# A change to a kernel

A Trainium2 kernel in Tile for eight cores. Each change is traced through the code before it is run; then its result is given, and at the end why.

## The reference

~~~python
import numpy as np
import jax
import jax.numpy as jnp
def _softmax(x, axis=-1):
    return jax.nn.softmax(x, axis=axis)
def _gelu(x):
    return jax.nn.gelu(x, approximate=True)
def _silu(x):
    return jax.nn.silu(x)
def _sigmoid(x):
    return jax.nn.sigmoid(x)
def _layernorm(x, axis=-1, eps=1e-05):
    m = jnp.mean(x, axis=axis, keepdims=True)
    v = jnp.var(x, axis=axis, keepdims=True)
    return (x - m) / jnp.sqrt(v + eps)
def _scatter_add(tgt, idx, src, axis=0):
    return tgt.at[idx].add(src)
def _segment_sum(src, seg, n):
    return jax.ops.segment_sum(src, seg, n)
kernel_name = 'mk_prb_d1_jaxref_r8_384e9b'
def setup_float32(seed: int=0):
    np.random.seed(seed)
    _w = jnp.asarray
    def _L0_attn_setup():
        import math
        import jax, jax.numpy as jnp
        import numpy as np
        B, N, D = (4, 512, 128)
        H, M = (16, 64)
        HD = D // H
        EPS = 1e-06
        def favor_features(data, proj):
            hd = data.shape[-1]
            m = proj.shape[0]
            dn = data / math.sqrt(hd)
            norm_sq = 0.5 * jnp.sum(dn * dn, axis=-1, keepdims=True)
            comb = jnp.einsum('bhnd,md->bhnm', dn, proj) - norm_sq
            comb = comb - jnp.max(comb, axis=-1, keepdims=True)
            return jnp.exp(comb) / math.sqrt(m) + EPS
        key = jax.random.key(0)
        ks = jax.random.split(key, 6)
        x = jax.random.normal(ks[0], (B, N, D), dtype=jnp.float32)
        qkv_w = jax.random.normal(ks[1], (3 * D, D), dtype=jnp.float32) * (1.0 / math.sqrt(D))
        qkv_b = jnp.zeros((3 * D,), dtype=jnp.float32)
        proj_w = jax.random.normal(ks[2], (D, D), dtype=jnp.float32) * (1.0 / math.sqrt(D))
        proj_b = jnp.zeros((D,), dtype=jnp.float32)
        pm = jax.random.normal(ks[3], (M, HD), dtype=jnp.float32)
        pm = pm / jnp.linalg.norm(pm, axis=-1, keepdims=True)
        return {'x': x, 'qkv_w': qkv_w, 'qkv_b': qkv_b, 'proj_w': proj_w, 'proj_b': proj_b, 'projection_matrix': pm}
    _L0_attn_in = _L0_attn_setup()
    def _L0_ffn_setup():
        import jax, jax.numpy as jnp
        import numpy as np
        E = 8
        D = 128
        H = 256
        TOP_K = 2
        key = jax.random.key(0)
        k_x, k_g, k_w1, k_w2 = jax.random.split(key, 4)
        B, S = (4, 256)
        inp = {'input': jax.random.normal(k_x, (B, S, D), dtype=jnp.float32), 'Wg': jax.random.normal(k_g, (D, E), dtype=jnp.float32) * 0.02, 'W1': jax.random.normal(k_w1, (E, D, H), dtype=jnp.float32) * 0.02, 'b1': jnp.zeros((E, H), dtype=jnp.float32), 'W2': jax.random.normal(k_w2, (E, H, D), dtype=jnp.float32) * 0.02, 'b2': jnp.zeros((E, D), dtype=jnp.float32)}
        return inp
    _L0_ffn_in = _L0_ffn_setup()
    _d = {'L0_attn_x': _L0_attn_in['x'], 'L0_attn_qkv_w': _L0_attn_in['qkv_w'], 'L0_attn_qkv_b': _L0_attn_in['qkv_b'], 'L0_attn_proj_w': _L0_attn_in['proj_w'], 'L0_attn_proj_b': _L0_attn_in['proj_b'], 'L0_attn_projection_matrix': _L0_attn_in['projection_matrix'], 'L0_ffn_Wg': _L0_ffn_in['Wg'], 'L0_ffn_W1': _L0_ffn_in['W1'], 'L0_ffn_b1': _L0_ffn_in['b1'], 'L0_ffn_W2': _L0_ffn_in['W2'], 'L0_ffn_b2': _L0_ffn_in['b2']}
    _x0 = _d['L0_attn_x']
    _d['L0_attn_x'] = jax.random.normal(jax.random.fold_in(jax.random.key(0), 1), (8, 1024, 128), dtype=_x0.dtype)
    del _x0
    return _d
def reference_float32(L0_attn_x, L0_attn_qkv_w, L0_attn_qkv_b, L0_attn_proj_w, L0_attn_proj_b, L0_attn_projection_matrix, L0_ffn_Wg, L0_ffn_W1, L0_ffn_b1, L0_ffn_W2, L0_ffn_b2):
    def _L0_attn_ref(x, qkv_w, qkv_b, proj_w, proj_b, projection_matrix):
        import math
        import jax, jax.numpy as jnp
        import numpy as np
        B, N, D = (4, 512, 128)
        H, M = (16, 64)
        HD = D // H
        EPS = 1e-06
        def favor_features(data, proj):
            hd = data.shape[-1]
            m = proj.shape[0]
            dn = data / math.sqrt(hd)
            norm_sq = 0.5 * jnp.sum(dn * dn, axis=-1, keepdims=True)
            comb = jnp.einsum('bhnd,md->bhnm', dn, proj) - norm_sq
            comb = comb - jnp.max(comb, axis=-1, keepdims=True)
            return jnp.exp(comb) / math.sqrt(m) + EPS
        b, n, d = x.shape
        qkv = x @ qkv_w.T + qkv_b
        qkv = qkv.reshape(b, n, 3, H, HD)
        qkv = jnp.transpose(qkv, (2, 0, 3, 1, 4))
        q, k, v = (qkv[0], qkv[1], qkv[2])
        q_p = favor_features(q, projection_matrix)
        k_p = favor_features(k, projection_matrix)
        kv = jnp.einsum('bhnm,bhnv->bhmv', k_p, v)
        out = jnp.einsum('bhnm,bhmv->bhnv', q_p, kv)
        k_sum = jnp.sum(k_p, axis=2)
        normalizer = jnp.einsum('bhnm,bhm->bhn', q_p, k_sum)[..., None]
        out = out / (normalizer + EPS)
        out = jnp.transpose(out, (0, 2, 1, 3)).reshape(b, n, d)
        return out @ proj_w.T + proj_b
    def _L0_ffn_ref(input, Wg, W1, b1, W2, b2):
        import jax, jax.numpy as jnp
        import numpy as np
        E = 8
        D = 128
        H = 256
        TOP_K = 2
        logits = jnp.einsum('bsd,de->bse', input, Wg)
        probs = jax.nn.softmax(logits, axis=-1)
        top_vals, top_idx = jax.lax.top_k(probs, TOP_K)
        top_vals = top_vals / jnp.sum(top_vals, axis=-1, keepdims=True)
        onehot = jax.nn.one_hot(top_idx, E, dtype=input.dtype)
        mask = jnp.sum(onehot, axis=2)
        scores = jnp.sum(onehot * top_vals[..., None], axis=2)
        xm = input[None] * jnp.moveaxis(mask, -1, 0)[..., None]
        h = jnp.einsum('ebsd,edh->ebsh', xm, W1) + b1[:, None, None, :]
        h = jax.nn.relu(h)
        y = jnp.einsum('ebsh,ehd->ebsd', h, W2) + b2[:, None, None, :]
        out = jnp.sum(y * jnp.moveaxis(scores, -1, 0)[..., None], axis=0)
        return out
    x = L0_attn_x
    xn = _layernorm(x, axis=-1)
    x = x + _L0_attn_ref(xn, L0_attn_qkv_w, L0_attn_qkv_b, L0_attn_proj_w, L0_attn_proj_b, L0_attn_projection_matrix) + _L0_ffn_ref(xn, L0_ffn_Wg, L0_ffn_W1, L0_ffn_b1, L0_ffn_W2, L0_ffn_b2)
    return x
_drawn_inputs = setup_float32
def setup_float32(seed=0):
    import zlib
    import numpy as np
    out = dict(_drawn_inputs(seed))
    spreads = {'L0_attn_qkv_b': (0.0, 0.1),
     'L0_attn_proj_b': (0.0, 0.1),
     'L0_ffn_b1': (0.0, 0.538),
     'L0_ffn_b2': (0.0, 0.1)}
    factors = {'L0_attn_projection_matrix': 8.0}
    for name, (base, spread) in spreads.items():
        noise = np.random.default_rng([zlib.crc32(name.encode()), seed]).standard_normal(out[name].shape)
        drawn = base * np.exp(spread * noise) if base else spread * noise
        out[name] = jnp.asarray(drawn.astype(out[name].dtype))
    for name, factor in factors.items():
        out[name] = (out[name] * factor).astype(out[name].dtype)
    return out
def setup_inputs():
    return {k: jnp.asarray(v).astype(jnp.bfloat16) for k, v in setup_float32(0).items()}
def reference(**inputs):
    out = reference_float32(**{k: v.astype(jnp.float32) for k, v in inputs.items()})
    return jax.tree.map(lambda v: v.astype(jnp.bfloat16), out)
~~~

## The kernel

This version passes the check below. Lines that stand in the diff are not repeated here, as marked.

~~~python
import math
import ml_dtypes
import numpy as np
from concourse import bass, mybir
from concourse.libnrt import PhysicalAddress, get_dma_mask_from_physical, logical_to_physical_core_id
BF = mybir.dt.bfloat16
F32 = mybir.dt.float32
ALU = mybir.AluOpType
ACT = mybir.ActivationFunctionType
AX = mybir.AxisListType
PSUM = bass.MemoryType.PSUM
# ... lines 12 to 18 stand in the diff
def _constants():
# ... lines 20 to 48 stand in the diff
        at[k] = (n, n + v.shape[1])
        n += v.shape[1]
        parts.append(v)
    return at, np.concatenate(parts, 1).astype(ml_dtypes.bfloat16)
def kernel(tc, ins, outs):
    nc = tc.nc
    out = outs[0]
# ... lines 56 to 207 stand in the diff
        d8 = wp.tile([128, T, 8], F32, name="d8")
        nc.vector.tensor_tensor(out=d8[:], in0=lg[:], in1=top[:, :, 0:1].broadcast_to([128, T, 8]), op=ALU.subtract)
        e8 = wp.tile([128, T, 8], F32, name="e8")
        nc.scalar.activation(out=e8[:], in_=d8[:], func=ACT.Exp)
        k8 = wp.tile([128, T, 8], F32, name="k8")
        nc.vector.tensor_tensor(out=k8[:], in0=lg[:], in1=top[:, :, 1:2].broadcast_to([128, T, 8]), op=ALU.is_ge)
        nc.vector.tensor_tensor(out=k8[:], in0=k8[:], in1=e8[:], op=ALU.mult)
        z8 = wp.tile([128, T], F32, name="z8")
        nc.vector.tensor_reduce(out=z8[:], in_=k8[:], op=ALU.add, axis=AX.X)
        nc.vector.reciprocal(out=z8[:], in_=z8[:])
        s8 = wp.tile([128, T, 8], BF, name="s8")
        nc.vector.tensor_tensor(out=s8[:], in0=k8[:], in1=z8[:].unsqueeze(2).broadcast_to([128, T, 8]), op=ALU.mult)
        sT_ps = psm.tile([64, 128], BF, name="sT_ps", tag="m")
        nc.tensor.transpose(sT_ps[:], s8[:].rearrange("p t e -> p (t e)"), ident)
# ... lines 222 to 266 stand in the diff
                    stop=True,
# ... lines 268 to 385 stand in the diff
            for arm in tc.SwitchCoreId([mybir.EngineType.Pool, mybir.EngineType.SP]):
                rank = arm.logical % 8
                base = arm.logical - rank
                n4 = arm.node_id_4
                me = arm.pa.phys
                dst = logical_to_physical_core_id(base, n4, trn_type="TRN2")
                pa = PhysicalAddress.from_phys(dst)
                if not rank:
                    cc.wait_entry_barrier(synchronizes=[every[:]])
                for k, (t0, n) in enumerate(CHUNKS):
                    fs = slice(t0 * 128, (t0 + n) * 128)
                    if rank:
                        cc.remote_dma(
                            every[:, rank, fs], y[:].rearrange("p t d -> p (t d)")[:, fs], remote_sem=cc.sems[k],
                            pid=pa.pnc, routing_id=pa.rid, dma_engine_mask=get_dma_mask_from_physical(me, dst),
                        )
                    else:
                        total = 0
                        for r in range(1, 8):
                            ph = logical_to_physical_core_id(base + r, n4, trn_type="TRN2")
                            total += bin(get_dma_mask_from_physical(ph, dst)).count("1")
                        cc.wait_inc(cc.sems[k], total, acquire=[every[:, :, fs]])
                        nc.sync.dma_start(out=ov[:, 0, fs], in_=y[:].rearrange("p t d -> p (t d)")[:, fs])
                        nc.sync.dma_start(out=ov[:, 1:8, fs], in_=every[:, 1:8, fs])
~~~

## The check

Each version is built for the chip and then run in the instruction-level simulator with its race detector on. The run must end, and the outputs must be finite and agree with the reference within bounds. A version can fail by a data race, a semaphore race, a deadlock, NaN or inf, wrong values, a read of memory that it has not written, or a refusal by the build. The simulator fills memory that was never written with NaN and refuses most reads of bytes that still belong to an earlier tile. Tile gives a tile its slot at its first write; tiles of one tag take their slots in the order in which the code first writes them, while other ready work may be reordered; a deadlock over slots is found when the kernel is built.

## Change 1, to the kernel above

~~~diff
--- before.py
+++ after.py
@@ -12,7 +12,8 @@
 T = 8
 EPS = 1e-6
 LN_EPS = 1e-5
-ACT_EXPERTS = (0, 1, 2, 3)
+ACT_EXPERTS = (0, 1, 2, 3, 4, 5)
+DVE_EXPERTS = (6, 7)
 CHUNKS = ((0, 4), (4, 4))
 def input_shard_spec():
     return {"L0_attn_x": (("core_a", "core_b", "hbm"), None, None)}
@@ -20,29 +21,19 @@
     p = np.arange(128)
     cols = {}
     cols["ident"] = np.eye(128)
+    blk = np.zeros((128, 16))
+    blk[p, p // 8] = 1.0
+    cols["pmask"] = blk
     cols["neg"] = -np.eye(128)
-    m = np.eye(128)
-    m[127, :] = -1.0
-    m[:, 127] = 0.0
-    cols["center"] = m
-    blk = np.zeros((128, 8))
-    blk[p, (p // 8) % 8] = 1.0
-    cols["pmask"] = blk
-    ind = np.zeros((128, 4, 128))
-    for q in range(0, 128, 8):
-        jj = (q % 64) // 8
-        ind[q, jj // 2, (jj % 2) * 64 : (jj % 2) * 64 + 64] = -1.0
-    cols["ind"] = ind.reshape(128, 512)
-    pair = np.zeros((128, 16))
-    for hh in range(2):
-        pair[hh * 64 : hh * 64 + 64, hh * 8 : hh * 8 + 8] = 1.0
-    cols["pair"] = pair
+    ind = np.zeros((128, 2, 128))
+    for h in range(16):
+        a = (h % 4) // 2
+        ind[8 * h, a, (h % 2) * 64 : (h % 2) * 64 + 64] = -1.0
+    cols["ind"] = ind.reshape(128, 256)
     tm = np.zeros((128, 8))
     tm[np.arange(64), np.arange(64) // 8] = 1.0
     cols["tmask"] = tm
-    one = np.zeros((128, 128))
-    one[0, 127] = 1.0
-    cols["row127"] = one
+    cols["tie"] = np.tile((np.arange(8) * -1e-6)[None, :], (128, 8))
     at, parts = {}, []
     n = 0
     for k, v in cols.items():
@@ -56,152 +47,140 @@
     x_in = ins["L0_attn_x"]
     at, cval = _constants()
     cdram = nc.inline_tensor(cval, name="consts_bf16")
-    tie = np.tile((np.arange(8) * -1e-6).astype(np.float32)[None, :], (128, 8))
-    tdram = nc.inline_tensor(tie.astype(np.float32), name="consts_tie")
     sdram = nc.dram_tensor("scores_bounce", [64, 128], BF)
+    W1, Wg = ins["L0_ffn_W1"], ins["L0_ffn_Wg"]
     with (
         tc.tile_pool(name="const", bufs=1) as cp,
         tc.tile_pool(name="work", bufs=1) as wp,
         tc.tile_pool(name="fpool", bufs=3) as fp,
         tc.tile_pool(name="small", bufs=4) as sp,
-        tc.tile_pool(name="ps_sc", bufs=2, space=PSUM) as psc,
-        tc.tile_pool(name="ps_h", bufs=2, space=PSUM) as psh,
+        tc.tile_pool(name="ps_big", bufs=1, space=PSUM) as psb,
         tc.tile_pool(name="ps_kv", bufs=1, space=PSUM) as pskv,
         tc.tile_pool(name="ps_m", bufs=1, space=PSUM) as psm,
     ):
         nc.scalar.preload_act_table_set("natural_log_exp_and_others")
         x = wp.tile([128, T, 128], BF, name="x")
         xv = x_in[0, :, :].rearrange("(p t) d -> p t d", t=T)
-        nc.sync.dma_start(out=x[:, 0:4, :], in_=xv[:, 0:4, :])
-        nc.sync.dma_start(out=x[:, 4:8, :], in_=xv[:, 4:8, :])
+        for h in range(2):
+            nc.sync.dma_start(out=x[:, 4 * h : 4 * h + 4, :], in_=xv[:, 4 * h : 4 * h + 4, :])
         C = cp.tile([128, cval.shape[1]], BF, name="C")
         nc.scalar.dma_start(out=C[:], in_=cdram[:, :])
         cc_ = lambda k: C[:, at[k][0] : at[k][1]]
-        wq = cp.tile([128, 3, 128], BF, name="wq")
-        nc.scalar.dma_start(out=wq[:], in_=ins["L0_attn_qkv_w"][:, :].rearrange("(c o) d -> o c d", o=128))
-        bq = cp.tile([128, 3], BF, name="bq")
-        nc.scalar.dma_start(out=bq[:], in_=ins["L0_attn_qkv_b"][:].rearrange("(c o) -> o c", o=128))
         pm = cp.tile([64, 8], BF, name="pm")
         nc.scalar.dma_start(out=pm[:], in_=ins["L0_attn_projection_matrix"][:, :])
-        tiec = cp.tile([128, 64], F32, name="tiec")
-        nc.sync.dma_start(out=tiec[:], in_=tdram[:, :])
+        wq = cp.tile([128, 3, 128], BF, name="wq")
+        nc.sync.dma_start(out=wq[:], in_=ins["L0_attn_qkv_w"][:, :].rearrange("(c o) d -> o c d", o=128))
+        bq = cp.tile([128, 3], BF, name="bq")
+        nc.sync.dma_start(out=bq[:], in_=ins["L0_attn_qkv_b"][:].rearrange("(c o) -> o c", o=128))
+        wgraw = cp.tile([128, 2, 8], BF, name="wgraw")
+        nc.sync.dma_start(out=wgraw[:, 0, :], in_=Wg[:, :])
+        nc.sync.dma_start(out=wgraw[:, 1, :], in_=Wg[127:128, :].broadcast_to([128, 8]))
         w1raw = cp.tile([128, 8, 256], BF, name="w1raw")
-        nc.sync.dma_start(out=w1raw[:], in_=ins["L0_ffn_W1"][:, :, :].rearrange("e d h -> d e h"))
-        wgraw = cp.tile([128, 8], BF, name="wgraw")
-        nc.sync.dma_start(out=wgraw[:], in_=ins["L0_ffn_Wg"][:, :])
-        b1r = cp.tile([1, 2048], BF, name="b1r")
-        nc.sync.dma_start(out=b1r[:], in_=ins["L0_ffn_b1"][:, :].flatten().rearrange("(o n) -> o n", o=1))
+        nc.sync.dma_start(out=w1raw[:], in_=W1[:, :, :].rearrange("e d h -> d e h"))
+        w1last = cp.tile([128, 8, 256], BF, name="w1last")
+        nc.sync.dma_start(
+            out=w1last[:], in_=W1[:, 127:128, :].rearrange("e d h -> d e h").broadcast_to([128, 8, 256])
+        )
+        wp_raw = cp.tile([128, 128], BF, name="wp_raw")
+        nc.sync.dma_start(out=wp_raw[:], in_=ins["L0_attn_proj_w"][:, :])
         w2 = cp.tile([128, 16, 128], BF, name="w2")
-        nc.gpsimd.dma_start(out=w2[:], in_=ins["L0_ffn_W2"][:, :, :].rearrange("e (c h) d -> h (e c) d", h=128))
-        wp_raw = cp.tile([128, 128], BF, name="wp_raw")
-        nc.gpsimd.dma_start(out=wp_raw[:], in_=ins["L0_attn_proj_w"][:, :])
+        nc.sync.dma_start(out=w2[:], in_=ins["L0_ffn_W2"][:, :, :].rearrange("e (c h) d -> h (e c) d", h=128))
         b2rep = cp.tile([64, 128], BF, name="b2rep")
         for t in range(T):
-            nc.gpsimd.dma_start(out=b2rep[t * 8 : t * 8 + 8, :], in_=ins["L0_ffn_b2"][:, :])
+            nc.sync.dma_start(out=b2rep[t * 8 : t * 8 + 8, :], in_=ins["L0_ffn_b2"][:, :])
         b2blk = cp.tile([65, T, 128], BF, name="b2blk")
-        pb = cp.tile([1, 128], BF, name="pb")
-        nc.gpsimd.dma_start(out=pb[:], in_=ins["L0_attn_proj_b"][:].rearrange("(o n) -> o n", o=1))
+        nc.sync.dma_start(
+            out=b2blk[64:65, :, :], in_=ins["L0_attn_proj_b"][:].unsqueeze(0).unsqueeze(0).broadcast_to([1, T, 128])
+        )
         ident = cc_("ident")
-        mhalf = cp.tile([128, T], F32, name="mhalf")
-        nc.gpsimd.memset(mhalf[:], -0.5)
-        kvblk = cp.tile([128, 8, 32], BF, name="kvblk")
-        nc.gpsimd.memset(kvblk[:], 0.0)
-        denblk = cp.tile([128, 8, 32], BF, name="denblk")
-        nc.gpsimd.memset(denblk[:], 0.0)
-        vaug = cp.tile([128, T, 8, 17], BF, name="vaug")
-        nc.gpsimd.memset(vaug[:], 1.0)
+        eps_t = cp.tile([128, 1], F32, name="eps_t")
+        nc.gpsimd.memset(eps_t[:], LN_EPS)
+        xn = wp.tile([128, T, 128], BF, name="xn")
+        nc.gpsimd.memset(xn[:, :, 127:128], 1.0)
         ones = cp.tile([128, 128], BF, name="ones")
         nc.gpsimd.memset(ones[:], 1.0)
+        vaug = cp.tile([128, T, 16, 9], BF, name="vaug")
+        nc.gpsimd.memset(vaug[:, :, :, 8:9], 1.0)
+        sT = cp.tile([65, 128], BF, name="sT")
+        nc.gpsimd.memset(sT[64:65, :], 1.0)
+        kvq = cp.tile([128, 8, 18], BF, name="kvq")
+        nc.gpsimd.memset(kvq[:], 0.0)
         qm = cp.tile([128, T, 16, 8], BF, name="qm")
         nc.gpsimd.memset(qm[:], 0.0)
-        sT = cp.tile([65, 128], BF, name="sT")
-        nc.gpsimd.memset(sT[64:65, :], 1.0)
-        xn = wp.tile([128, T, 128], BF, name="xn")
+        big = psb.tile([128, 6, 512], F32, name="big")
+        pmr = cp.tile([64, 16, 8], BF, name="pmr")
+        nc.vector.tensor_copy(pmr[:], pm[:].unsqueeze(1).broadcast_to([64, 16, 8]))
+        pm_ps = big[:, 5, 0:64]
+        nc.tensor.matmul(pm_ps, lhsT=pmr[:].rearrange("m r d -> m (r d)"), rhs=ident[0:64, 0:64], start=True, stop=True)
+        pmt = cp.tile([128, 64], BF, name="pmt")
+        nc.scalar.copy(pmt[:], pm_ps)
+        pm2 = cp.tile([128, 16, 64], BF, name="pm2")
+        nc.gpsimd.tensor_tensor(
+            out=pm2[:],
+            in0=pmt[:].unsqueeze(1).broadcast_to([128, 16, 64]),
+            in1=cc_("pmask").unsqueeze(2).broadcast_to([128, 16, 64]),
+            op=ALU.mult,
+        )
+        wqs = cp.tile([128, 3, 128], BF, name="wqs")
+        nc.vector.tensor_tensor(
+            out=wqs[:, :, 0:127], in0=wq[:, :, 0:127], in1=wq[:, :, 127:128].broadcast_to([128, 3, 127]), op=ALU.subtract
+        )
+        nc.vector.tensor_copy(wqs[:, :, 127], bq[:])
+        wT_ps = big[:, 4, :].bitcast(BF).rearrange("p (c o) -> p c o", o=128)
+        for c in range(3):
+            nc.tensor.transpose(wT_ps[:, c, :], wqs[:, c, :], ident)
+        wT = cp.tile([128, 4, 128], BF, name="wT")
+        nc.scalar.copy(wT[:, 0:3, :], wT_ps[:, 0:3, :])
         st = wp.tile([128, T, 6], F32, name="st")
         mv = wp.tile([128, T, 2], F32, name="mv")
         rstd = wp.tile([128, T], F32, name="rstd")
         nmr = wp.tile([128, T], F32, name="nmr")
+        xT = wp.tile([128, T, 128], BF, name="xT")
         for h in range(2):
             for t in range(h * 4, h * 4 + 4):
                 nc.vector.bn_stats(out=st[:, t, :], in_=x[:, t, :])
+            for t in range(h * 4, h * 4 + 4):
                 nc.vector.bn_aggr(out=mv[:, t, :], in_=st[:, t, :])
             sl = slice(h * 4, h * 4 + 4)
-            nc.gpsimd.tensor_scalar(out=rstd[:, sl], in0=mv[:, sl, 1], scalar1=LN_EPS, scalar2=None, op0=ALU.add)
-            nc.gpsimd.tensor_tensor(out=rstd[:, sl], in0=rstd[:, sl], in1=mhalf[:, sl], op=ALU.pow)
+            nc.scalar.activation(out=rstd[:, sl], in_=mv[:, sl, 1], func=ACT.Ln, bias=eps_t[:])
+            nc.scalar.activation(out=rstd[:, sl], in_=rstd[:, sl], func=ACT.Exp, scale=-0.5)
             nc.vector.scalar_tensor_tensor(
                 out=nmr[:, sl], in0=mv[:, sl, 0], scalar=-1.0, in1=rstd[:, sl], op0=ALU.mult, op1=ALU.mult
             )
+            xT_ps = big[:, h, :].bitcast(BF)[:, 0:512].rearrange("p (t n) -> p t n", n=128)
             for t in range(h * 4, h * 4 + 4):
-                if t % 2 == 0:
+                if t % 2 == 1:
                     nc.scalar.activation(
-                        out=xn[:, t, :], in_=x[:, t, :], func=ACT.Identity, scale=rstd[:, t : t + 1], bias=nmr[:, t : t + 1]
+                        out=xn[:, t, 0:127], in_=x[:, t, 0:127], func=ACT.Identity, scale=rstd[:, t : t + 1], bias=nmr[:, t : t + 1]
                     )
                 else:
                     nc.vector.tensor_scalar(
-                        out=xn[:, t, :], in0=x[:, t, :], scalar1=rstd[:, t : t + 1], scalar2=nmr[:, t : t + 1],
+                        out=xn[:, t, 0:127], in0=x[:, t, 0:127], scalar1=rstd[:, t : t + 1], scalar2=nmr[:, t : t + 1],
                         op0=ALU.mult, op1=ALU.add,
                     )
-            nc.gpsimd.memset(xn[:, sl, 127:128], 1.0)
-        wqs = cp.tile([128, 3, 128], BF, name="wqs")
-        for c in range(3):
-            nc.vector.tensor_scalar(
-                out=wqs[:, c, :], in0=wq[:, c, :], scalar1=wq[:, c, 127:128], scalar2=None, op0=ALU.subtract
-            )
-            nc.vector.tensor_copy(wqs[:, c, 127:128], bq[:, c : c + 1])
-        wT_ps = psm.tile([128, 4, 128], BF, name="wT_ps", tag="m")
-        for c in range(3):
-            nc.tensor.transpose(wT_ps[:, c, :], wqs[:, c, :], ident)
-        nc.tensor.transpose(wT_ps[:, 3, :], wp_raw[:], ident)
-        wT = cp.tile([128, 4, 128], BF, name="wT")
-        nc.vector.tensor_copy(wT[:], wT_ps[:])
-        pmr = cp.tile([64, 16, 8], BF, name="pmr")
-        nc.vector.tensor_copy(pmr[:], pm[:].unsqueeze(1).broadcast_to([64, 16, 8]))
-        pm_ps = psm.tile([128, 64], F32, name="pm_ps", tag="m")
-        nc.tensor.matmul(pm_ps[:], lhsT=pmr[:].rearrange("m r d -> m (r d)"), rhs=ident[0:64, 0:64], start=True, stop=True)
-        pmt = cp.tile([128, 64], BF, name="pmt")
-        nc.vector.tensor_copy(pmt[:], pm_ps[:])
-        pm2 = cp.tile([128, 8, 64], BF, name="pm2")
-        nc.vector.tensor_tensor(
-            out=pm2[:],
-            in0=pmt[:].unsqueeze(1).broadcast_to([128, 8, 64]),
-            in1=cc_("pmask").unsqueeze(2).broadcast_to([128, 8, 64]),
-            op=ALU.mult,
-        )
-        xT_ps = psc.tile([128, T, 128], BF, name="xT_ps", tag="sc")
-        for t in range(T):
-            nc.tensor.transpose(xT_ps[:, t, :], xn[:, t, :], ident)
-        xT = wp.tile([128, T, 128], BF, name="xT")
-        nc.vector.tensor_copy(xT[:, 0:4, :], xT_ps[:, 0:4, :])
-        nc.scalar.copy(xT[:, 4:8, :], xT_ps[:, 4:8, :])
+                nc.tensor.transpose(xT_ps[:, t % 4, :], xn[:, t, :], ident)
+            if h:
+                nc.scalar.copy(xT[:, sl, :], xT_ps)
+            else:
+                nc.vector.tensor_copy(xT[:, sl, :], xT_ps)
         xTf = xT[:].rearrange("d t n -> d (t n)")
-        kT_ps = psc.tile([128, 1024], F32, name="kT_ps", tag="sc")
+        wg = cp.tile([128, 2, 8], BF, name="wg")
+        wg32 = cp.tile([128, 8], F32, name="wg32")
+        nc.gpsimd.tensor_tensor(out=wg32[:], in0=wgraw[:, 0, :], in1=wgraw[:, 1, :], op=ALU.subtract)
+        nc.gpsimd.tensor_copy(wg[:, 0, :], wg32[:])
+        nc.gpsimd.tensor_tensor(out=wg[:, 1, :], in0=wg32[:], in1=wg[:, 0, :], op=ALU.subtract)
+        lg_ps = psm.tile([128, T, 8], F32, name="lg_ps", tag="m")
+        kT = wp.tile([128, 1024], BF, name="kT")
+        qT = wp.tile([128, 1024], BF, name="qT")
         for h in range(2):
             hs = slice(h * 512, h * 512 + 512)
-            nc.tensor.matmul(kT_ps[:, hs], lhsT=wT[:, 1, :], rhs=xTf[:, hs], start=True, stop=True)
-        kT = wp.tile([128, 1024], BF, name="kT")
-        nc.scalar.copy(kT[:, 0:512], kT_ps[:, 0:512])
-        nc.vector.tensor_copy(kT[:, 512:1024], kT_ps[:, 512:1024])
-        qT_ps = psc.tile([128, 1024], F32, name="qT_ps", tag="sc")
-        for h in range(2):
-            hs = slice(h * 512, h * 512 + 512)
-            nc.tensor.matmul(qT_ps[:, hs], lhsT=wT[:, 0, :], rhs=xTf[:, hs], start=True, stop=True)
-        qT = wp.tile([128, 1024], BF, name="qT")
-        nc.scalar.copy(qT[:], qT_ps[:])
-        v_ps = psc.tile([128, T, 128], F32, name="v_ps", tag="sc")
-        for t in range(T):
-            nc.tensor.matmul(v_ps[:, t, :], lhsT=xT[:, t, :], rhs=wT[:, 2, :], start=True, stop=True)
-        nc.scalar.copy(vaug[:, :, :, 0:16], v_ps[:].rearrange("p t (c u) -> p t c u", u=16))
-        wg_ps = psh.tile([128, 8], F32, name="wg_ps", tag="h")
-        nc.tensor.matmul(wg_ps[:], lhsT=cc_("center"), rhs=wgraw[:], start=True, stop=True)
-        wg = cp.tile([128, 2, 8], BF, name="wg")
-        nc.vector.tensor_copy(wg[:, 0, :], wg_ps[:])
-        nc.vector.tensor_tensor(out=wg[:, 1, :], in0=wg_ps[:], in1=wg[:, 0, :], op=ALU.subtract)
-        lg_ps = psh.tile([128, T, 8], F32, name="lg_ps", tag="h")
-        for t in range(T):
-            nc.tensor.matmul(lg_ps[:, t, :], lhsT=xT[:, t, :], rhs=wg[:, 0, :], start=True, stop=False)
-            nc.tensor.matmul(lg_ps[:, t, :], lhsT=xT[:, t, :], rhs=wg[:, 1, :], start=False, stop=True)
+            nc.tensor.matmul(big[:, 2 + h, :], lhsT=wT[:, 1, :], rhs=xTf[:, hs], start=True, stop=True)
+            for t in range(h * 4, h * 4 + 4):
+                nc.tensor.matmul(lg_ps[:, t, :], lhsT=xT[:, t, :], rhs=wg[:, 0, :], start=True, stop=False)
+                nc.tensor.matmul(lg_ps[:, t, :], lhsT=xT[:, t, :], rhs=wg[:, 1, :], start=False, stop=True)
+            nc.scalar.copy(kT[:, hs], big[:, 2 + h, :])
         lg = wp.tile([128, T, 8], F32, name="lg")
-        nc.vector.tensor_tensor(out=lg[:], in0=lg_ps[:], in1=tiec[:].rearrange("p (t e) -> p t e", e=8), op=ALU.add)
+        nc.vector.tensor_tensor(out=lg[:], in0=lg_ps[:], in1=cc_("tie").rearrange("p (t e) -> p t e", e=8), op=ALU.add)
         top = wp.tile([128, T, 8], F32, name="top")
         for t in range(T):
             nc.vector.max(out=top[:, t, :], in_=lg[:, t, :])
@@ -222,45 +201,41 @@
         nc.vector.tensor_copy(sT[0:64, :], sT_ps[:])
         nc.sync.dma_start(out=sdram[:, :], in_=sT[0:64, :])
         sB = wp.tile([128, T, 8, 128], BF, name="sB")
-        nc.sync.dma_start(
-            out=sB[:].rearrange("p t e n -> p (t e n)"),
-            in_=sdram[:, :].flatten().unsqueeze(0).broadcast_to([128, 8192]),
+        for h in range(4):
+            nc.sync.dma_start(
+                out=sB[:, 2 * h : 2 * h + 2, :, :].rearrange("p t e n -> p (t e n)"),
+                in_=sdram[16 * h : 16 * h + 16, :].flatten().unsqueeze(0).broadcast_to([128, 2048]),
+            )
+        for t in range(T):
+            nc.tensor.matmul(
+                big[:, 4 + t // 4, (t % 4) * 128 : (t % 4) * 128 + 128], lhsT=xT[:, t, :], rhs=wT[:, 2, :], start=True, stop=True
+            )
+        nc.scalar.copy(
+            vaug[:, :, :, 0:8].rearrange("p t h u -> p (t h) u"), big[:, 4:6, :].rearrange("p b (x u) -> p (b x) u", u=8)
         )
         w1 = cp.tile([128, 8, 256], BF, name="w1")
-        w1f = w1[:].rearrange("d e h -> d (e h)")
-        for i in range(4):
-            wps = psh.tile([128, 512], F32, name="wps", tag="h")
-            cs = slice(i * 512, i * 512 + 512)
-            nc.tensor.matmul(
-                wps[:], lhsT=cc_("center"), rhs=w1raw[:].rearrange("d e h -> d (e h)")[:, cs], start=True, stop=False
-            )
-            nc.tensor.matmul(wps[:], lhsT=cc_("row127")[0:1, :], rhs=b1r[:, cs], start=False, stop=True)
-            nc.scalar.copy(w1f[:, cs], wps[:])
+        nc.gpsimd.tensor_tensor(out=w1[:], in0=w1raw[:], in1=w1last[:], op=ALU.subtract)
+        nc.sync.dma_start(out=w1[127:128, :, :], in_=ins["L0_ffn_b1"][:, :].unsqueeze(0))
         nc.gpsimd.tensor_tensor(
             out=b2blk[0:64, :, :],
             in0=b2rep[:].unsqueeze(1).broadcast_to([64, T, 128]),
             in1=cc_("tmask")[0:64, :].unsqueeze(2).broadcast_to([64, T, 128]),
             op=ALU.mult,
         )
-        nc.gpsimd.dma_start(out=b2blk[64:65, :, :], in_=ins["L0_attn_proj_b"][:].unsqueeze(0).unsqueeze(0).broadcast_to([1, T, 128]))
         SC = 1.0 / math.sqrt(8.0)
-        kv_ps = pskv.tile([128, 2, 8, 17], F32, name="kv_ps")
-        for t in range(T):
-            nc.tensor.matmul(
-                kv_ps[:, 1, :, :], lhsT=ones[:], rhs=vaug[:, t, :, :], start=(t == 0), stop=False, skip_group_check=True
-            )
+        kv_ps = pskv.tile([128, 2, 144], F32, name="kv_ps", tag="kv")
         pm2f = pm2[:].rearrange("p j m -> p (j m)")
         for t in range(T):
             ts_ = slice(t * 128, t * 128 + 128)
-            ps = psc.tile([128, 16, 64], F32, name="ps_k", tag="sc")
+            b = 2 * (t % 3)
+            ps = big[:, b : b + 2, :].rearrange("p f (h m) -> p (f h) m", m=64)
             for f in range(2):
-                r = slice(64 * f, 64 * f + 64)
-                nc.tensor.matmul(ps[:, 8 * f : 8 * f + 8, :], lhsT=kT[r, ts_], rhs=pm2f[r, :], start=True, stop=False, skip_group_check=True)
+                nc.tensor.matmul(big[:, b + f, :], lhsT=kT[:, ts_], rhs=pm2f[:, 512 * f : 512 * f + 512], start=True, stop=False, skip_group_check=True)
             km = sp.tile([128, 16], BF, name="km")
-            nc.vector.tensor_reduce(out=km[:], in_=ps[:], op=ALU.max, axis=AX.X)
+            nc.vector.tensor_reduce(out=km[:], in_=ps, op=ALU.max, axis=AX.X)
             for f in range(2):
                 nc.tensor.matmul(
-                    ps[:, 8 * f : 8 * f + 8, :],
+                    big[:, b + f, :],
                     lhsT=cc_("neg"),
                     rhs=km[:, 8 * f : 8 * f + 8].unsqueeze(2).broadcast_to([128, 8, 64]),
                     start=False,
@@ -268,118 +243,179 @@
                     skip_group_check=True,
                 )
             F = fp.tile([128, 8, 128], BF, name="F")
-            nc.scalar.activation(out=F[:].rearrange("p c u -> p (c u)"), in_=ps[:].rearrange("p h m -> p (h m)"), func=ACT.Exp, scale=SC)
+            nc.scalar.activation(out=F[:].rearrange("p c u -> p (c u)"), in_=big[:, b : b + 2, :].rearrange("p f n -> p (f n)"), func=ACT.Exp, scale=SC)
             for c in range(8):
                 nc.tensor.matmul(
-                    kv_ps[:, 0, c, :], lhsT=F[:, c, :], rhs=vaug[:, t, c, :], start=False, stop=(t == T - 1), skip_group_check=True
+                    kv_ps[:, 0, 18 * c : 18 * c + 18], lhsT=F[:, c, :],
+                    rhs=vaug[:, t, 2 * c : 2 * c + 2, :].rearrange("p h u -> p (h u)"),
+                    start=(t == 0), stop=(t == T - 1), skip_group_check=True,
                 )
-        vs = wp.tile([128, 8, 17], F32, name="vs")
-        nc.vector.tensor_scalar(out=vs[:], in0=kv_ps[:, 1, :, :], scalar1=8.0 * EPS, scalar2=None, op0=ALU.mult)
-        kvs = wp.tile([128, 8, 17], F32, name="kvs")
-        nc.vector.tensor_tensor(out=kvs[:], in0=kv_ps[:, 0, :, :], in1=vs[:], op=ALU.add)
-        pair = cc_("pair")
-        for ce in range(2):
-            nc.vector.tensor_tensor(
-                out=kvblk[:, ce::2, ce * 16 : ce * 16 + 16],
-                in0=kvs[:, ce::2, 0:16],
-                in1=pair.unsqueeze(1).broadcast_to([128, 4, 16]),
-                op=ALU.mult,
+            nc.tensor.matmul(
+                kv_ps[:, 1, :], lhsT=ones[:], rhs=vaug[:, t, :, :].rearrange("p h u -> p (h u)"),
+                start=(t == 0), stop=(t == T - 1), skip_group_check=True,
             )
-            nc.vector.tensor_tensor(
-                out=denblk[:, ce::2, ce * 16 : ce * 16 + 16],
-                in0=kvs[:, ce::2, 16:17].broadcast_to([128, 4, 16]),
-                in1=pair.unsqueeze(1).broadcast_to([128, 4, 16]),
-                op=ALU.mult,
-            )
-        cs_ps = psm.tile([128, 2], F32, name="cs_ps", tag="m")
-        for c in range(8):
-            j = c // 2
-            jr = slice(32 * j, 32 * j + 32)
-            for n, blk in ((0, kvblk), (1, denblk)):
-                nc.tensor.matmul(cs_ps[jr, n : n + 1], lhsT=blk[:, c, :], rhs=ones[:, 0:1], start=(c % 2 == 0), stop=(c % 2 == 1), skip_group_check=True, tile_position=(0, 32 * j))
-        csb = wp.tile([128, 2], F32, name="csb")
-        nc.vector.tensor_scalar(out=csb[:, 0:1], in0=cs_ps[:, 0:1], scalar1=8.0 * EPS, scalar2=None, op0=ALU.mult)
+            if t == 1:
+                for h in range(2):
+                    hs = slice(h * 512, h * 512 + 512)
+                    nc.tensor.matmul(big[:, 4 + h, :], lhsT=wT[:, 0, :], rhs=xTf[:, hs], start=True, stop=True)
+                    nc.scalar.copy(qT[:, hs], big[:, 4 + h, :])
+                wp_ps = psm.tile([128, 128], BF, name="wp_ps", tag="m")
+                nc.tensor.transpose(wp_ps[:], wp_raw[:], ident)
+                nc.scalar.copy(wT[:, 3, :], wp_ps[:])
+        vs = wp.tile([128, 144], F32, name="vs")
+        nc.vector.tensor_scalar(out=vs[:], in0=kv_ps[:, 1, :], scalar1=8.0 * EPS, scalar2=None, op0=ALU.mult)
+        for hh in range(2):
+            r = slice(64 * hh, 64 * hh + 64)
+            v3 = lambda a: a.rearrange("p (c u) -> p c u", u=18)[r, :, 9 * hh : 9 * hh + 9]
+            nc.vector.tensor_tensor(out=kvq[r, :, 9 * hh : 9 * hh + 9], in0=v3(kv_ps[:, 0, :]), in1=v3(vs[:]), op=ALU.add)
+        c8 = wp.tile([128, 144], BF, name="c8")
         nc.vector.tensor_scalar(
-            out=csb[:, 1:2], in0=cs_ps[:, 1:2], scalar1=8.0 * EPS, scalar2=64.0 * EPS, op0=ALU.mult, op1=ALU.add
-        )
-        qmT = wp.tile([128, T, 128], BF, name="qmT")
-        for g in range(2):
-            for t in range(4 * g, 4 * g + 4):
-                ts_ = slice(t * 128, t * 128 + 128)
-                ps = psc.tile([128, 16, 64], F32, name="ps_q", tag="sc")
-                for f in range(2):
-                    r = slice(64 * f, 64 * f + 64)
-                    nc.tensor.matmul(ps[:, 8 * f : 8 * f + 8, :], lhsT=qT[r, ts_], rhs=pm2f[r, :], start=True, stop=True)
-                nc.vector.tensor_reduce(out=qm[:, t, :, 0], in_=ps[:], op=ALU.max, axis=AX.X)
-            qm_ps = psm.tile([128, 4, 128], BF, name="qm_ps", tag="m")
-            for t in range(4):
-                nc.tensor.transpose(qm_ps[:, t, :], qm[:, 4 * g + t, :, :].rearrange("p h d -> p (h d)"), ident)
-            nc.vector.tensor_copy(qmT[:, 4 * g : 4 * g + 4, :], qm_ps[:])
-        qmTf = qmT[:].rearrange("p t n -> p (t n)")
-        ind = cc_("ind").rearrange("p (c u) -> p c u", c=4)
+            out=c8[:], in0=kvq[:].rearrange("p c u -> p (c u)"), scalar1=8.0 * EPS, scalar2=None, op0=ALU.mult
+        )
         xs = {}
         for e in ACT_EXPERTS:
             xs[e] = wp.tile([128, T, 128], BF, name=f"xs{e}")
-            nc.gpsimd.tensor_tensor(out=xs[e][:], in0=xT[:], in1=sB[:, :, e, :], op=ALU.mult)
-        Eq = wp.tile([128, 4, 2, 1024], BF, name="Eq")
+        for g in range(2):
+            for e in ACT_EXPERTS:
+                s4 = slice(4 * g, 4 * g + 4)
+                nc.gpsimd.tensor_tensor(out=xs[e][:, s4, :], in0=xT[:, s4, :], in1=sB[:, s4, e, :], op=ALU.mult)
+        Eq = wp.tile([128, 8, 1024], BF, name="Eq")
         hT = wp.tile([128, 16, 1024], BF, name="hT")
-        attnT = wp.tile([128, 1024], BF, name="attnT")
+        attnT = wp.tile([128, T, 128], BF, name="attnT")
         y = wp.tile([128, T, 128], BF, name="y")
-        for g in range(2):
+        po = {}
+        def chunk(g, e, c2, bank):
             gs = slice(512 * g, 512 * g + 512)
-            for cq in range(4):
-                ps = psc.tile([128, 2, 512], F32, name="ps_e", tag="sc")
-                for f in range(2):
-                    r = slice(64 * f, 64 * f + 64)
-                    nc.tensor.matmul(ps[:, f, :], lhsT=pm2f[r, cq * 128 : cq * 128 + 128], rhs=qT[r, gs], start=True, stop=False)
-                for f in range(2):
-                    r = slice(64 * f, 64 * f + 64)
-                    nc.tensor.matmul(ps[:, f, :], lhsT=ind[r, cq, :], rhs=qmTf[r, gs], start=False, stop=True)
-                nc.scalar.activation(out=Eq[:, cq, :, gs], in_=ps[:], func=ACT.Exp, scale=SC)
-            nd = psc.tile([128, 2, 512], F32, name="nd", tag="sc")
-            for n, blk in ((1, denblk), (0, kvblk)):
-                for s_ in range(2):
-                    for j in range(4):
-                        c = 2 * j + s_
-                        f, cq = c // 4, c % 4
-                        nc.tensor.matmul(
-                            nd[32 * j : 32 * j + 32, n, :], lhsT=blk[:, c, :], rhs=Eq[:, cq, f, gs], start=(s_ == 0), stop=(s_ == 1),
-                            tile_position=(0, 32 * j), skip_group_check=True,
-                        )
-            ln = sp.tile([128, 512], F32, name="ln", bufs=2)
-            nc.scalar.activation(out=ln[:], in_=nd[:, 1, :], func=ACT.Ln, bias=csb[:, 1:2])
-            rd = sp.tile([128, 512], F32, name="rd", bufs=2)
-            nc.scalar.activation(out=rd[:], in_=ln[:], func=ACT.Exp, scale=-1.0)
-            nc.vector.scalar_tensor_tensor(
-                out=attnT[:, gs], in0=nd[:, 0, :], scalar=csb[:, 0:1], in1=rd[:], op0=ALU.add, op1=ALU.mult
-            )
-            for i in range(16):
-                e, c2 = i // 2, i % 2
-                e = (e // 2) + 4 * (e % 2)
-                ch = 2 * e + c2
-                hp = psh.tile([128, 512], F32, name="hp", tag="h")
-                rhs = xs[e][:].rearrange("d t n -> d (t n)") if e in xs else xTf
-                nc.tensor.matmul(hp[:], lhsT=w1[:, e, c2 * 128 : c2 * 128 + 128], rhs=rhs[:, gs], start=True, stop=True)
-                if e in xs:
-                    nc.scalar.activation(out=hT[:, ch, gs], in_=hp[:], func=ACT.Relu)
-                else:
-                    nc.vector.scalar_tensor_tensor(
-                        out=hT[:, ch, gs].rearrange("h (t n) -> h t n", n=128),
-                        in0=hp[:].rearrange("h (t n) -> h t n", n=128),
-                        scalar=0.0,
-                        in1=sB[:, 4 * g : 4 * g + 4, e, :],
-                        op0=ALU.max,
-                        op1=ALU.mult,
-                    )
-            po = psm.tile([128, 4, 128], F32, name="po", tag="m")
+            ch = 2 * e + c2
+            rhs = xs[e][:].rearrange("d t n -> d (t n)") if e in xs else xTf
+            nc.tensor.matmul(big[:, bank, :], lhsT=w1[:, e, c2 * 128 : c2 * 128 + 128], rhs=rhs[:, gs], start=True, stop=True)
+            if e in xs:
+                nc.scalar.activation(out=hT[:, ch, gs], in_=big[:, bank, :], func=ACT.Relu)
+            else:
+                nc.vector.scalar_tensor_tensor(
+                    out=hT[:, ch, gs].rearrange("h (t n) -> h t n", n=128),
+                    in0=big[:, bank, :].rearrange("h (t n) -> h t n", n=128),
+                    scalar=0.0,
+                    in1=sB[:, 4 * g : 4 * g + 4, e, :],
+                    op0=ALU.max,
+                    op1=ALU.mult,
+                )
+        def down(g, e, c2):
+            ch = 2 * e + c2
             for tl in range(4):
                 t = 4 * g + tl
                 ts_ = slice(t * 128, t * 128 + 128)
-                nc.tensor.matmul(po[:, tl, :], lhsT=sT[:], rhs=b2blk[:, t, :], start=True, stop=False)
-                nc.tensor.matmul(po[:, tl, :], lhsT=attnT[:, ts_], rhs=wT[:, 3, :], start=False, stop=False)
-                for ch in range(16):
-                    nc.tensor.matmul(po[:, tl, :], lhsT=hT[:, ch, ts_], rhs=w2[:, ch, :], start=False, stop=(ch == 15))
-            nc.vector.tensor_tensor(out=y[:, 4 * g : 4 * g + 4, :], in0=po[:], in1=x[:, 4 * g : 4 * g + 4, :], op=ALU.add)
+                nc.tensor.matmul(po[g][:, tl, :], lhsT=hT[:, ch, ts_], rhs=w2[:, ch, :], start=False, stop=False, skip_group_check=True)
+        def start_po(g):
+            for tl in range(4):
+                nc.tensor.matmul(po[g][:, tl, :], lhsT=sT[:], rhs=b2blk[:, 4 * g + tl, :], start=True, stop=False, skip_group_check=True)
+        po0 = pskv.tile([128, 4, 128], F32, name="po0", tag="kv")
+        po[0] = po0
+        qmT = wp.tile([128, T, 128], BF, name="qmT")
+        work = [(e, c2) for e in ACT_EXPERTS for c2 in range(2)]
+        pend = []
+        nb = 0
+        for t in range(T):
+            ts_ = slice(t * 128, t * 128 + 128)
+            b = 2 * (t % 2)
+            ps = big[:, b : b + 2, :].rearrange("p f (h m) -> p (f h) m", m=64)
+            for f in range(2):
+                nc.tensor.matmul(big[:, b + f, :], lhsT=qT[:, ts_], rhs=pm2f[:, 512 * f : 512 * f + 512], start=True, stop=True)
+            nc.vector.tensor_reduce(out=qm[:, t, :, 0], in_=ps, op=ALU.max, axis=AX.X)
+            if t % 2 == 1:
+                p2 = slice(t - 1, t + 1)
+                qm_ps = psm.tile([128, 2, 128], BF, name="qm_ps", tag="m")
+                for i in range(2):
+                    nc.tensor.transpose(qm_ps[:, i, :], qm[:, t - 1 + i, :, :].rearrange("p h d -> p (h d)"), ident)
+                nc.vector.tensor_copy(qmT[:, p2, :], qm_ps[:])
+            if t == 0:
+                start_po(0)
+            for _ in range(2 if t % 2 else 1):
+                e, c2 = work.pop(0)
+                chunk(0, e, c2, 4 + nb % 2)
+                nb += 1
+                pend.append((e, c2))
+                if len(pend) > 1:
+                    down(0, *pend.pop(0))
+        down(0, *pend.pop(0))
+        qmTf = qmT[:].rearrange("p t n -> p (t n)")
+        ind = cc_("ind").rearrange("p (a u) -> p a u", a=2)
+        for e in DVE_EXPERTS:
+            for c2 in range(2):
+                chunk(0, e, c2, 4 + nb % 2)
+                nb += 1
+        for p in range(4):
+            pr = slice(256 * p, 256 * p + 256)
+            for a in range(2):
+                hc = slice(256 * a, 256 * a + 256)
+                for q in range(4):
+                    r = slice(32 * q, 32 * q + 32)
+                    c = 2 * q + a
+                    nc.tensor.matmul(
+                        big[:, q, hc], lhsT=pm2f[r, 128 * c : 128 * c + 128], rhs=qT[r, pr], start=True, stop=False,
+                        tile_position=(32 * q, 0), skip_group_check=True,
+                    )
+                for q in range(4):
+                    r = slice(32 * q, 32 * q + 32)
+                    nc.tensor.matmul(
+                        big[:, q, hc], lhsT=ind[r, a, :], rhs=qmTf[r, pr], start=False, stop=True,
+                        tile_position=(32 * q, 0), skip_group_check=True,
+                    )
+                nc.scalar.activation(
+                    out=Eq[:].rearrange("p (q a) n -> p a q n", a=2)[:, a, :, pr], in_=big[:, 0:4, hc], func=ACT.Exp, scale=SC
+                )
+            nd = psm.tile([128, 2, 144], F32, name="nd", tag="m")
+            for i in range(2):
+                t = 2 * p + i
+                ts_ = slice(128 * t, 128 * t + 128)
+                nc.tensor.matmul(nd[:, i, :], lhsT=ones[:], rhs=c8[:], start=True, stop=False, skip_group_check=True)
+                for c in range(8):
+                    nc.tensor.matmul(
+                        nd[:, i, 18 * c : 18 * c + 18], lhsT=Eq[:, c, ts_], rhs=kvq[:, c, :], start=False, stop=True, skip_group_check=True
+                    )
+            ndv = nd[:].rearrange("p i (h u) -> p i h u", u=9)
+            rd = sp.tile([128, 2, 16], F32, name="rd")
+            nc.vector.tensor_scalar(out=rd[:], in0=ndv[:, :, :, 8], scalar1=64.0 * EPS, scalar2=None, op0=ALU.add)
+            nc.vector.reciprocal(out=rd[:], in_=rd[:])
+            at_ = sp.tile([128, 2, 16, 8], BF, name="at_")
+            nc.vector.tensor_tensor(
+                out=at_[:], in0=ndv[:, :, :, 0:8], in1=rd[:].unsqueeze(3).broadcast_to([128, 2, 16, 8]), op=ALU.mult
+            )
+            aT_ps = psm.tile([128, 2, 128], BF, name="aT_ps", tag="m")
+            for i in range(2):
+                nc.tensor.transpose(aT_ps[:, i, :], at_[:, i, :, :].rearrange("p h u -> p (h u)"), ident)
+            nc.vector.tensor_copy(attnT[:, 2 * p : 2 * p + 2, :], aT_ps[:])
+            if p == 1:
+                for e in DVE_EXPERTS:
+                    for c2 in range(2):
+                        down(0, e, c2)
+                for tl in range(4):
+                    nc.tensor.matmul(po[0][:, tl, :], lhsT=attnT[:, tl, :], rhs=wT[:, 3, :], start=False, stop=True, skip_group_check=True)
+                nc.vector.tensor_tensor(out=y[:, 0:4, :], in0=po[0][:], in1=x[:, 0:4, :], op=ALU.add)
+        po1 = pskv.tile([128, 4, 128], F32, name="po1", tag="kv")
+        po[1] = po1
+        start_po(1)
+        order = []
+        for e in range(6):
+            for c2 in range(2):
+                order.append((e, c2))
+                if len(order) % 4 == 1:
+                    i = len(order) // 4
+                    order.append((DVE_EXPERTS[i // 2 % 2], i % 2)) if i < 4 else None
+        rest = [w for w in [(e, c2) for e in range(8) for c2 in range(2)] if w not in order]
+        order += rest
+        pend = []
+        for e, c2 in order:
+            chunk(1, e, c2, nb % 6)
+            nb += 1
+            pend.append((e, c2))
+            if len(pend) > 2:
+                down(1, *pend.pop(0))
+        for w in pend:
+            down(1, *w)
+        for tl in range(4):
+            nc.tensor.matmul(po[1][:, tl, :], lhsT=attnT[:, 4 + tl, :], rhs=wT[:, 3, :], start=False, stop=True, skip_group_check=True)
+        nc.vector.tensor_tensor(out=y[:, 4:8, :], in0=po[1][:], in1=x[:, 4:8, :], op=ALU.add)
         every = wp.tile([128, 8, T * 128], BF, name="every")
         ov = out[:, :, :].rearrange("r (p t) d -> p r (t d)", t=T)
         with tc.collective(replica_groups=[list(range(8))], shared_outs=[every[:]], sems=len(CHUNKS)) as cc:
~~~

### Trace

1. Hunks in order.
 - Constants: `pmask` becomes 16 wide, `ind` becomes [128,2,128], `tie` moves into the bf16 table, and center, pair and row127 go. Experts split 6/2.
 - Pools: `ps_sc` and `ps_h` go. `big` [128,6,512] F32 arrives, with `ps_kv` and `ps_m` at bufs=1.
 - Loads: most weights move to the sync queue. New `w1last` and `wgraw[:, 1, :]` hold the broadcast row 127.
 - Prologue: rstd by Ln and Exp, xn column 127 by memset, transposes into views of `big`, vaug as [128,T,16,9].
 - Router: Wg high and low parts on gpsimd, and lg_ps in tag m.
 - sB in four DMAs. w1 by subtraction, then a DMA of b1 into row 127.
 - K phase: one bank per f, kv_ps [128,2,144], new start flags.
 - Q phase: `chunk`, `down`, `start_po`, po0 and po1 in tag kv, nd in tag m with a token-major layout.

2. PSUM space. `big` takes 6×2048 bytes, six banks. `ps_kv` and `ps_m` take one each. The total is 8 of 8. kv_ps is 288 fp32 = 1152 bytes, nd is 288 fp32, po0 is 512 fp32, and each fits one bank. Space closes. SBUF loses and gains tiles of 2 to 34 KiB. Among the larger ones, hT 32768, sB, Eq and `every` 16384 each, vaug 2304 and xs 12288 sum far below 208 KiB.

3. Constants. `blk[p, p // 8]` gives head h on partitions 8h..8h+7. `ind[8h, (h%4)//2, ...]` matches qm, whose max sits at column 8h. `tie` is [128,64] and views as (t e). The columns total 128+16+128+256+8+64 = 600. Every `cc_` name used is present: ident, neg, pmask, ind, tmask, tie.

4. First writes of new operands. xn[:, :, 127:128] is memset before the transposes, and columns 0:127 are written by either engine. vaug column 8 is memset and columns 0:8 come from `big[:, 4:6, :]`: 2×512/8 = 128 = 8×16 groups, so the shapes agree. wT[:, 3, :] is written at t == 1 and first read at p == 1. b2blk row 64 comes by DMA and rows 0:64 by gpsimd. The `w1[127:128]` DMA follows the gpsimd write of the same bytes, an overlap that the tile dependencies order. sT row 64 is memset.

5. Engine legality. gpsimd touches pmt, pm2, w1raw, w1last, wgraw, xs, xT and sB among others, all in SBUF. The bf16 transposes of wqs and xn go into `big` through a bitcast, and each 128-column run is even and aligned. The VectorE pairs take at most one PSUM input, for example `v3(kv_ps)` with `v3(vs)`, nd with rd, po with x. With r = 64:128 both inputs start in the same quadrant.

6. Row tiles. For p=0, a=0, matmul q uses tile_position (32q,0) and writes bank q. Can two row tiles meet in one bank? Bank q is only given row tile q, for the pm2f product and for `ind`, so the four banks are separate. The a=1 start clears the bank's bits but not the a=0 data, whose group is finished. The Exp read of banks 0..3 is ordered by bank tracking. That place is clean.

7. Slots. Tag kv goes kv_ps, po0, po1. kv_ps is last read for kvq before `start_po(0)` needs the slot. po0 is last read by the y add at p == 1, before `start_po(1)`. Tag m goes lg_ps, sT_ps, wp_ps, qm_ps four times, then nd and aT_ps alternating. Each aT_ps needs only at_, which reads nd. No cycle appears.

8. Work list. Chunks per t are 1,2,1,2,1,2,1,2 = 12, equal to 6×2. The DVE experts are computed afterwards and summed at p == 1. In the second half, experts 0..5 give 12 entries and four DVE entries are inserted at lengths 1, 5, 9 and 13, so 16 in all with `rest` empty. All channels are counted once.

9. Do the start flags of kv_ps keep t=0? At t=0 the loop issues c=0..7 with `start=(t == 0)` into `kv_ps[:, 0, 18c:18c+18]`, all in one bank and over all four quadrants. The Trainium skill's PSUM page says that a first_mm matmul clears the written bits of the whole 2 KiB bank in the quadrants it writes. After c=7 only columns 126..143 have bits set. Then `kv_ps[:, 1, :]` with start=True, columns 144..287 of the same bank, clears those as well.

10. Middle trip t=1: c=0 has start=False and its bits are clear, so it overwrites columns 0..17 with the t=1 product. The same holds for c=1..7. The t=0 contribution is lost from all 144 columns. Row 1 keeps its bits, so t=1..7 add there properly. By t=7, kv_ps[:, 0] holds t=1..7 and kv_ps[:, 1] holds t=0..7. Numerator and denominator both miss the same 128 tokens of 1024, so the ratio stays finite but shifts.

11. Does `start_po` fare better? It issues tl=0..3, each start=True, at columns 128tl..128tl+127 of the one bank of po[g]. After tl=3 only columns 384..511 hold set bits. The first `down(0, 0, 0)` writes tl=0 with start=False where the bits are clear, so it overwrites `sT @ b2blk`. The same happens for tl=1 and tl=2, and only tl=3 adds. From the next `down` on, all four accumulate.

12. What is lost there is the score-weighted b2 plus proj_b, for t=0,1,2 and again t=4,5,6. Both biases have spread 0.1 in the inputs, so six eighths of the tokens miss a term of roughly 0.12 beside outputs near 1. `skip_group_check=True` silences a group check and does not alter the bits. MATMULs complete in program order on TensorE, so the issue order traced is the order of effect.

13. Is nd alike? For i=0, ones@c8 starts over columns 0..143 and the c products then add where bits are set. i=1 starts only after i=0 is complete, and clearing bits leaves its data. nd is sound. lg_ps also finishes each t before the next start. In the K scores, `big[:, b + f, :]` is a single full-bank group per bank, sound too.

14. Weighing. No race, cycle, unwritten read or illegal operand was found. Two certain losses stand on every schedule: the t=0 part of kv_ps[:, 0], and the bias term of po for three of every four token tiles. Both leave finite numbers, and the second is large against bf16 rounding. The run is expected to end and then disagree with the reference. The remaining doubt is how wide the bounds are.

Verdict before the run: it gives wrong values (chance of passing: 8 in 100).

### Result

The version gave wrong values.

~~~text
AssertionError: relative error 1.071931e-01 > 2e-2
assert 0.10719314469305545 < 0.02
~~~

## Trying a fix

Steps 9 to 12 found it. The relative error 1.071931e-01 against 2e-2 fits mainly the lost `sT`/`b2blk` bias in tiles 0 to 2 of each `po[g]`; `kv_ps[:, 0]` loses t=0 too. Each shared bank needs a single start, on its first matmul.

~~~diff
--- before.py
+++ after.py
@@ -245,14 +245,14 @@
             F = fp.tile([128, 8, 128], BF, name="F")
             nc.scalar.activation(out=F[:].rearrange("p c u -> p (c u)"), in_=big[:, b : b + 2, :].rearrange("p f n -> p (f n)"), func=ACT.Exp, scale=SC)
+            nc.tensor.matmul(
+                kv_ps[:, 1, :], lhsT=ones[:], rhs=vaug[:, t, :, :].rearrange("p h u -> p (h u)"),
+                start=(t == 0), stop=(t == T - 1), skip_group_check=True,
+            )
             for c in range(8):
                 nc.tensor.matmul(
                     kv_ps[:, 0, 18 * c : 18 * c + 18], lhsT=F[:, c, :],
                     rhs=vaug[:, t, 2 * c : 2 * c + 2, :].rearrange("p h u -> p (h u)"),
-                    start=(t == 0), stop=(t == T - 1), skip_group_check=True,
+                    start=False, stop=(t == T - 1), skip_group_check=True,
                 )
-            nc.tensor.matmul(
-                kv_ps[:, 1, :], lhsT=ones[:], rhs=vaug[:, t, :, :].rearrange("p h u -> p (h u)"),
-                start=(t == 0), stop=(t == T - 1), skip_group_check=True,
-            )
             if t == 1:
                 for h in range(2):
@@ -309,5 +309,5 @@
         def start_po(g):
             for tl in range(4):
-                nc.tensor.matmul(po[g][:, tl, :], lhsT=sT[:], rhs=b2blk[:, 4 * g + tl, :], start=True, stop=False, skip_group_check=True)
+                nc.tensor.matmul(po[g][:, tl, :], lhsT=sT[:], rhs=b2blk[:, 4 * g + tl, :], start=(tl == 0), stop=False, skip_group_check=True)
         po0 = pskv.tile([128, 4, 128], F32, name="po0", tag="kv")
         po[0] = po0
~~~

The ones matmul at t=0 now clears the `kv_ps` bank once; each column's first product overwrites and the seven later ones add. `start_po` clears once at tl=0, and tl=1 to 3 overwrite before any `down`. The ones matmul needs no `F`, so placing it first suits any ready order. Space and tag order stay as they were. The remaining risk is a smaller numerical fault in the new attention layout, hidden by the lost bias. Chance of passing: 87 in 100.

The patched version passed the check.

The run confirms the moved ones matmul and the flags of `start_po` together; neither hunk was tested alone, and the patched version was not run on a chip. The patch cures the fault and keeps the whole change, with no order added beyond the one TensorE queue. "Each shared bank needs a single start" is false as a general rule: `nd` still starts at both i=0 and i=1, each after the earlier group is complete. No other printed place needs mending.

## Why change 1 failed

The rule is from the Trainium skill's PSUM page: a matmul with the start flag clears the written bits of its whole 2 KiB bank in the quadrants it writes, and a later matmul without it overwrites where the bit is clear. By that measured rule a chip loses the same terms without an error.

The earlier kernel issued all the ones products first, with one start at t=0 and `start=False` for `F`, and finished each `po` range before starting the next.

The trace in hindsight. The verdict before the run was right. Steps 9 to 12 decided it by following the written bits, and they hold. Step 2's "tiles of 2 to 34 KiB" is false: the largest SBUF tile is hT at 16 × 1024 × 2 = 32768 bytes, 32 KiB, and it stands before and after the change; tiles far below 2 KiB, such as `eps_t`, also come in. Step 13 is borne out as far as the pass shows: the patched version leaves the flags of `nd` as they were. Step 14's doubt about the width of the bounds is settled: the error is about five times the limit. The 0.12 in step 12 was an estimate; it agrees with the result, but the shares of the two losses were not run apart. No step rested on left-out lines.

To carry over. When a change lets several accumulation groups stay open in one PSUM bank, list the matmuls in issue order and check that no matmul with the start flag writes a quadrant of that bank between the first and last product of another group in the same quadrant. Groups in different quadrants of a bank do not clear each other.
